# A change to a kernel

A Trainium2 kernel in raw Bass. Each change is traced through the code before it is run; then its result is given, and at the end why.

## The inputs

From the reference program:

~~~python
kernel_name = 'mk_xattn_ffn_d1_seqx_r8_a7a450'
~~~

The reference program's inputs, by name, type and shape:

~~~text
x: float32 [16, 128, 256]
ctx_1024: float32 [16, 128, 128]
L0_xattn_Wq: float32 [256, 2048]
L0_xattn_Wk: float32 [128, 2048]
L0_xattn_Wv: float32 [128, 2048]
L0_xattn_Wo: float32 [2048, 256]
L0_xattn_gq: float32 [128]
L0_xattn_gk: float32 [128]
L0_ffn_w_gate: float32 [1024, 256]
L0_ffn_w_up: float32 [1024, 256]
L0_ffn_w_down: float32 [256, 1024]
L0_ffn_ln_weight: float32 [1024]
~~~

## The kernel

This version passes the check below. Parts that the changes do not touch are left out, as marked.

~~~python
from contextlib import ExitStack
import concourse.bass as bass
from concourse import mybir
from concourse.alu_op_type import AluOpType as ALU
F32 = mybir.dt.float32
F16 = mybir.dt.float16
ACT = mybir.ActivationFunctionType
AX_X = mybir.AxisListType.X
ABSMAX = bass.bass_isa.ReduceOp.absmax
RADD = bass.bass_isa.ReduceOp.add
P = 128
B, SQ, DM = 16, 128, 256
SKV, CD = 128, 128
H, D = 16, 128
INNER = H * D
FF = 1024
KT = DM // P
G, HG = 4, 4
GW = HG * D
NT = B * G
FJ = FF // P
ATT_EPS = 1e-5
LN_EPS = 1e-5
Q_EPS = 1e-5
RMS_EPS = 1e-6
TINY = 1e-15
ROUND = 12582912.0
TOP = 4096.0
H_SCALE = 256.0
Q_SHIFT = 2.0 ** -13
SQ_SHIFT = 2.0 ** -21
K_SCALE = 256.0
P_SCALE = 32768.0
O_SHIFT = 2.0 ** -12
AT_SSQ, AT_TK, AT_S, AT_TP, AT_O, AT_E = 1, 2, 3, 4, 5, 6
AT_T, AT_GU, AT_HT, AT_DN = 1, 2, 5, 6
SLOTS = 4
def build_program(nc, x, ctx, ctxT, wq, wk, wvT, wo, gq, gk, wgT, wuT, wdT, lnw, out):
    stack = ExitStack()
    with stack:
        def sb(name, shape, dt=F32):
            return stack.enter_context(nc.sbuf_tensor(name, shape, dt))
        def pb(name, shape, dt=F32):
            return stack.enter_context(nc.psum_tensor(name, shape, dt))
        def sem(name):
            return stack.enter_context(nc.semaphore(name))
# ... lines 47 to 53 left out
        stage = sb("stage", [P, 6144])
        wq_f = stage[:, 0:KT * INNER].rearrange("p (k n) -> p k n", k=KT)
        wk_f = stage[:, KT * INNER:6144]
# ... lines 57 to 60 left out
        A_f = A_raw[:, :].rearrange("p (h n) -> p h n", h=H)
        wvo = sb("wvo", [P, 6144])
        wvT_f = wvo[:, 0:H * CD].rearrange("p (h c) -> p h c", h=H)
        wo_f = wvo[:, H * CD:6144].rearrange("p (h n) -> p h n", h=H)
# ... lines 65 to 67 left out
        st6 = sb("st6", [P, B, 6])
        mv = sb("mv", [P, B, 2])
        rstd = sb("rstd", [P, B])
        negh = sb("negh", [P, 16])
        amax = sb("amax", [P, 4])
        gmax = sb("gmax", [P, 4])
        scl = sb("scl", [P, 4])
        amaxA = sb("amaxA", [P, 1])
        gmaxA = sb("gmaxA", [P, 1])
# ... lines 77 to 95 left out
        rq = sb("rq", [P, 4, HG])
        smax = sb("smax", [P, 2, HG])
        nbias = sb("nbias", [P, 2, HG])
# ... lines 99 to 104 left out
        hf = phl[:, 0, :, :].rearrange("p a n -> p (a n)").bitcast(F32).rearrange("p (s n) -> p s n", s=2)
        hs = phl[:, 1, :, :].rearrange("p s (a n) -> p s a n", a=2)
        ohl = sb("ohl", [P, 2, 2, GW], F16)
        KQ = pb("KQ", [P, 2 * GW])
        SO = pb("SO", [P, 2 * GW])
        KB, QB = KQ[:, 0:GW], KQ[:, GW:2 * GW]
        SB, OB = SO[:, 0:GW], SO[:, GW:2 * GW]
        TK = pb("TK", [P, 2 * GW], F16)
        TP = pb("TP", [P, 2 * GW], F16)
        EB = pb("EB", [P, 512])
        MB = pb("MB", [P, 512])
        x_in = [sem(f"x_in{i}") for i in range(4)]
        wq_in = sem("wq_in")
        wk_in = sem("wk_in")
        cT_in = sem("cT_in")
# ... lines 120 to 128 left out
        amax_ok = sem("amax_ok")
# ... lines 130 to 132 left out
        hhi_ok = sem("hhi_ok")
        hlo_ok = sem("hlo_ok")
# ... lines 135 to 138 left out
        A_ps = sem("A_ps")
        A_cp = sem("A_cp")
# ... lines 141 to 148 left out
        rk_ok = sem("rk_ok")
        kn_ok = sem("kn_ok")
# ... lines 151 to 153 left out
        kT_ok = sem("kT_ok")
        q_ps = sem("q_ps")
        qhi_ok = sem("qhi_ok")
        qlo_ok = sem("qlo_ok")
# ... lines 158 to 161 left out
        rq_ok = sem("rq_ok")
        s_ps = sem("s_ps")
        smax_ok = sem("smax_ok")
        nb_ok = sem("nb_ok")
        exp_ok = sem("exp_ok")
# ... lines 167 to 171 left out
        pT_ok = sem("pT_ok")
        o_ps = sem("o_ps")
        ohi_ok = sem("ohi_ok")
        olo_ok = sem("olo_ok")
        e_ps = sem("e_ps")
        x1_ok = sem("x1_ok")
        absum = sb("absum", [P, 3])
# ... lines 179 to 192 left out
        fvar = sb("fvar", [P, B])
# ... lines 194 to 197 left out
        def slots(ap, n):
            return ap.rearrange("p (s n) -> p s n", s=n)
# ... lines 200 to 206 left out
        wsum_ok = sem("wsum_ok")
# ... lines 208 to 210 left out
        wc_ok = sem("wc_ok")
        lnr_in = sem("lnr_in")
        f_st = sem("f_st")
        f_va = sem("f_va")
        f_rs = sem("f_rs")
# ... lines 216 to 240 left out
        f_out = sem("f_out")
        stored = [sem(f"stored{i}") for i in range(2)]
        block = stack.enter_context(nc.Block())
        def steps(eng, step, n, last):
            for b in (0, 1):
                for g in range(G):
                    step(b, g)
            with eng.Fori(2, n) as b:
                for g in range(G):
                    step(b, g)
            for s in range(n * G, n * G + last + 1):
                step(s // G, s % G)
        def live(b, g, off, n=NT):
            return not isinstance(b, int) or 0 <= G * b + g - off < n
        def now(b, g):
            return G * b + g if isinstance(b, int) else -1
        def batch(b, g, off):
            return b + (g - off) // G
        def need(eng, s, b, g, off, back=0):
            k = g - off + 1 - back
            if isinstance(b, int):
                if G * b + k > 0:
                    eng.wait_ge(s, G * b + k)
            else:
                eng.wait_ge(s, b * G + k)
        def pairs(matmul, out, left, right, start, stop):
            for n, (i, j) in enumerate(((0, 0), (0, 1), (1, 0))):
                last = matmul(out, lhsT=left(i), rhs=right(j), start=start and n == 0, stop=stop and n == 2)
            return last
        def heads(ap):
            return ap.rearrange("p (h n) -> p h n", h=HG)
        def spread(ap, n):
            return ap.rearrange("p (h a) -> p h a", a=1).to_broadcast([P, HG, n])
        def part(n, c):
            return lambda i: (wks[:, i, c] if n == "k" else wqs[:, i, :, c])
        def group_cols(g):
            return slice(g * GW, (g + 1) * GW)
# ... lines 278 to 282 left out
        splits.append((lambda i: cs[:, i, :, :], c_f[:, :, :], 1))
        SPLIT_AT = {-1: (0, 3), 0: (3, 5), 1: (5, 7), 2: (7, 9), 3: (9, 10), 4: (10, 11)}
        W_SPLIT, CT_SPLIT, C_SPLIT = 9, 10, 11
        @block.sync
        def _(sp):
            for i in range(4):
                sp.dma_start(xs[:, 4 * i:4 * i + 4, :],
                             x[4 * i:4 * i + 4].rearrange("b p n -> p b n")).then_inc(x_in[i], 16)
            sp.dma_start(wk_f, wk).then_inc(wk_in, 16)
            sp.dma_start(wvT_f, wvT.rearrange("(h d) c -> d h c", d=D)).then_inc(wvo_in, 16)
            sp.dma_start(wo_f, wo.rearrange("(h d) n -> d h n", d=D)).then_inc(wvo_in, 16)
            sp.dma_start(c_f, ctx.rearrange("b p n -> p b n")).then_inc(c_in, 16)
            sp.wait_ge(w_lo, W_SPLIT)
            for c, n, w in ((0, KT, wgT), (2048, KT, wuT), (4096, FJ, wdT)):
                sp.dma_start(stage[:, c:c + 2048].rearrange("p (k n) -> p k n", k=n),
                             w.rearrange("(k p) n -> p k n", p=P)).then_inc(ffn_in, 16)
            sp.wait_ge(w_lo, C_SPLIT)
            sp.dma_start(lnr, lnw.to_broadcast([P, FF])).then_inc(lnr_in, 16)
            for t in range(B):
                sp.wait_ge(f_out, t + 1)
                sp.dma_start(out[t], fo[:, t % 2, :]).then_inc(stored[t % 2], 16)
            for i in range(2):
                sp.wait_ge(stored[i], 16 * B // 2)
        @block.gpsimd
        def _(pool):
            pool.memset(ident[:, :], 0.0).then_inc(pchain, 1)
            pool.memset(negh[:, :], -0.5).then_inc(consts, 1)
            pool.memset(ones[:, :], 1.0).then_inc(consts, 1)
            pool.memset(roundc[:, :], ROUND).then_inc(consts, 1)
            pool.wait_ge(pchain, 1)
            pool.affine_select(out=ident[:, :], in_=ident[:, :], compare_op=ALU.not_equal, fill=1.0,
                               base=0, pattern=[[-1, P]], channel_multiplier=1).then_inc(consts, 1)
            pool.wait_ge(consts, 4)
            pool.wait_ge(stats, 1)
            pool.tensor_tensor(rstd[:, :], rstd[:, :], negh[:, 0:B], ALU.pow).then_inc(rstd_ok, 1)
            pool.wait_ge(amax_ok, 1)
            pool.partition_all_reduce(gmax[:, :], amax[:, :], P, ABSMAX).then_inc(gmax_ok, 1)
            def step(b, g):
                if live(b, g, 2):
                    s = (g - 2) % 2
                    need(pool, qse_ok, b, g, 2)
                    need(pool, exp_ok, b, g, 2, 4)
                    pool.tensor_tensor(rq[:, (g - 2) % 4, :], qse[:, s, :], negh[:, 0:HG],
                                       ALU.pow).then_inc(rq_ok, 1)
                    need(pool, khi_ok, b, g, 2)
                    pool.tensor_tensor(khl[:, s, 1, :], kn[:, s, :], khl[:, s, 0, :],
                                       ALU.subtract).then_inc(klo_ok, 1)
                if now(b, g) == 2:
                    pool.wait_ge(Amax_ok, 1)
                    pool.partition_all_reduce(gmaxA[:, :], amaxA[:, :], P, ABSMAX).then_inc(AgM_ok, 1)
                if live(b, g, 4):
                    s = (g - 4) % 2
                    need(pool, phi_ok, b, g, 4)
                    need(pool, pT_ps, b, g, 4, 2)
                    pool.tensor_tensor(phl[:, s, 1, :], pn[:, s, :], phl[:, s, 0, :],
                                       ALU.subtract).then_inc(plo_ok, 1)
                if live(b, g, 0):
                    s = g % 2
                    need(pool, kse_ok, b, g, 0)
                    need(pool, kn_ok, b, g, 0, 2)
                    pool.tensor_tensor(rk[:, s, :], kse[:, s, :], negh[:, 0:HG],
                                       ALU.pow).then_inc(rk_ok, 1)
                    need(pool, qsq_ok, b, g, 0)
                    need(pool, ssq_ps, b, g, 0, 2)
                    pool.tensor_tensor(qshl[:, s, 1, :], qsq[:, s, :], qshl[:, s, 0, :],
                                       ALU.subtract).then_inc(qslo_ok, 1)
                if now(b, g) == NT:
                    pool.wait_ge(wsum_ok, 1)
                    pool.partition_all_reduce(gsum[:, :], absum[:, :], P, RADD).then_inc(wgs_ok, 1)
            steps(pool, step, B, AT_E)
            pool.wait_ge(f_va, 1)
            pool.tensor_tensor(fvar[:, :], fvar[:, :], negh[:, 0:B], ALU.pow).then_inc(f_rs, 1)
            pool.wait_ge(lnr_in, 16)
            def ffn(b, g):
                if live(b, g, 3, B):
                    s, r = (g - 3) % 2, (g - 3) % SLOTS
                    need(pool, f_hh, b, g, 3)
                    need(pool, f_hr, b, g, 3, 2)
                    pool.tensor_tensor(hw[:, s, :], hh[:, s, :], lnr, ALU.mult).then_inc(f_hw, 1)
                    need(pool, f_va2, b, g, 3)
                    need(pool, f_s2, b, g, 3, 4)
                    pool.tensor_tensor(hrr[:, r, :], hva[:, r, :], negh[:, 0:1],
                                       ALU.pow).then_inc(f_rr, 1)
            steps(pool, ffn, B // G, AT_DN)
        @block.scalar
        def _(act):
            act.dma_start(cT_f, ctxT).then_inc(cT_in, 16)
# ... lines 370 to 372 left out
            def copy_scaled(o, i, s):
                return act.activation(o, i, ACT.Copy, scale=s)
            def h_high(b):
                act.wait_ge(h_ok, b + 1)
                if b >= 2:
                    act.wait_ge(hT_ps, b - 1)
                act.copy(hs[:, b % 2, 0, :], hf[:, b % 2, :]).then_inc(hhi_ok, 1)
            def h_out(b):
                act.wait_ge(hT_ps, b + 1)
                bank = (TK, TP)[b % 2]
                act.copy(hT[:, :, :, b * SQ:(b + 1) * SQ],
                         bank[:, 0:512].rearrange("p (a k n) -> p a k n", a=2, k=KT)).then_inc(hT_ok, 1)
            for b in range(B):
                h_high(b)
                if b >= 1:
                    h_out(b - 1)
            h_out(B - 1)
            for i in range(H // 2):
                act.wait_ge(A_ps, i + 1)
                bank = (KB, QB, SB, OB)[i % 4]
                act.copy(A_f[:, 2 * i:2 * i + 2, :],
                         bank.rearrange("p (h n) -> p h n", h=2)).then_inc(A_cp, 1)
            act.wait_ge(scales_ok, 1)
            def split(at):
                for dst, src, n in splits[slice(*SPLIT_AT.get(at, (0, 0)))]:
                    if at == 4:
                        act.wait_ge(c_in, 16)
                    copy_scaled(dst(0), src, scl[:, n:n + 1]).then_inc(w_hi, 1)
            split(-1)
            def step(b, g):
                split(now(b, g) if now(b, g) in range(5) else None)
                if now(b, g) == 4:
                    act.wait_ge(Ascl_ok, 1)
                    copy_scaled(As[:, 0, :, :], A_f, sclA[:, 0:1]).then_inc(A_hi, 1)
                if live(b, g, 0):
                    s = g % 2
                    need(act, q_ps, b, g, 0)
                    need(act, s_ps, b, g, 0, 4)
                    copy_scaled(qhl[:, g, 0, :], QB, gcol[:, 0:1])
                    need(act, qslo_ok, b, g, 0, 2)
                    act.activation(qsq[:, s, :], QB, ACT.Square, scale=SQ_SHIFT)
                    need(act, ssq_ps, b, g, 0, 2)
                    act.activation(qshl[:, s, 0, :], QB, ACT.Square, scale=SQ_SHIFT).then_inc(qsq_ok, 1)
                    need(act, k_ps, b, g, 0)
                    need(act, kse_ok, b, g, 0, 2)
                    for h in range(HG):
                        c = slice(h * D, (h + 1) * D)
                        ins = act.activation(kjunk[:, s, c], KB[:, c], ACT.Square, accum_out=kss[:, s, h:h + 1])
                    ins.then_inc(ksq_ok, 1)
                if live(b, g, AT_O):
                    s = (g - AT_O) % 2
                    need(act, o_ps, b, g, AT_O)
                    need(act, e_ps, b, g, AT_O, 2)
                    act.activation(ohl[:, s, 0, :], OB, ACT.Copy, scale=O_SHIFT).then_inc(ohi_ok, 1)
                if live(b, g, 1):
                    s = (g - 1) % 2
                    need(act, kn_ok, b, g, 1)
                    need(act, kT_ps, b, g, 1, 2)
                    act.copy(khl[:, s, 0, :], kn[:, s, :]).then_inc(khi_ok, 1)
                if live(b, g, AT_S):
                    s = (g - AT_S) % 2
                    need(act, nb_ok, b, g, AT_S)
                    need(act, pn_ok, b, g, AT_S, 2)
                    for h in range(HG):
                        c = slice(h * SKV, (h + 1) * SKV)
                        ins = act.activation(pe[:, s, c], SB[:, c], ACT.Exp,
                                             scale=rq[:, (g - AT_S) % 4, h:h + 1],
                                             bias=nbias[:, s, h:h + 1], accum_out=psm[:, s, h:h + 1])
                    ins.then_inc(exp_ok, 1)
                if NT <= now(b, g) < NT + 6:
                    i = G * b + g - NT
                    c = slice(i * 1024, (i + 1) * 1024)
                    act.wait_ge(wscl_ok, 1)
                    act.activation(stage[:, c], stage[:, c], ACT.Identity, scale=winv[:, i // 2:i // 2 + 1],
                                   bias=roundc[:, 0:1]).then_inc(wr_ok, 1)
            steps(act, step, B, AT_E)
            def ffn(b, g):
                if live(b, g, 3, B):
                    s, r = (g - 3) % 2, (g - 3) % SLOTS
                    need(act, f_hh, b, g, 3)
                    need(act, f_va2, b, g, 3, 4)
                    act.activation(hjunk[:, s, :], hh[:, s, :], ACT.Square,
                                   accum_out=hss[:, r, :]).then_inc(f_sq, 1)
                if live(b, g, AT_GU, B):
                    r = (g - AT_GU) % SLOTS
                    need(act, f_gu, b, g, AT_GU)
                    need(act, f_hh, b, g, AT_GU, 1)
                    act.activation(sil, KQ[:, :], ACT.Silu, scale=xcg[:, r, 0:1]).then_inc(f_sil, 1)
                if live(b, g, 4, B):
                    s, r = (g - 4) % 2, (g - 4) % SLOTS
                    need(act, f_s2, b, g, 4)
                    need(act, f_hq, b, g, 4, 2)
                    act.activation(hr[:, s, :], hw[:, s, :], ACT.Identity, scale=hfa[:, r, :],
                                   bias=roundc[:, 0:1]).then_inc(f_hr, 1)
                if live(b, g, AT_HT, B):
                    s = (g - AT_HT) % 2
                    need(act, f_hT_ps, b, g, AT_HT)
                    need(act, f_y, b, g, AT_HT, 2)
                    act.copy(hqT[:, s, :, :], TP[:, :].rearrange("p (j n) -> p j n", j=FJ)).then_inc(f_hT, 1)
                if live(b, g, 0, B):
                    s, r = g % 2, g % SLOTS
                    need(act, f_sx, b, g, 0)
                    need(act, f_xq, b, g, 0, 2)
                    act.activation(fxr[:, s, :], fx[:, s, :], ACT.Identity, scale=xsc[:, r, :],
                                   bias=roundc[:, 0:1]).then_inc(f_xr, 1)
            steps(act, ffn, B // G, AT_DN)
        @block.vector
        def _(dve):
            count = [0]
            def link(ins):
                count[0] += 1
                ins.then_inc(chain, 1)
                dve.wait_ge(chain, count[0])
# ... lines 486 to 498 left out
            dve.tensor_reduce(amax[:, 1:2], cT_f, axis=AX_X, op=ALU.max, apply_absolute_value=True)
            dve.wait_ge(rstd_ok, 1)
            link(dve.tensor_scalar(rstd[:, :], rstd[:, :], H_SCALE, None, ALU.mult))
            def h_low(b):
                dve.wait_ge(hhi_ok, b + 1)
                dve.tensor_tensor(hs[:, b % 2, 1, :], hf[:, b % 2, :], hs[:, b % 2, 0, :],
                                  ALU.subtract).then_inc(hlo_ok, 1)
            for b in range(B):
                if b >= 2:
                    h_low(b - 2)
                    dve.wait_ge(hlo_ok, b - 1)
                dve.tensor_scalar(hf[:, b % 2, :], xs[:, b, :], mv[:, b, 0:1], rstd[:, b:b + 1],
                                  ALU.subtract, ALU.mult).then_inc(h_ok, 1)
            h_low(B - 2)
            h_low(B - 1)
            dve.wait_ge(wk_in, 16)
            dve.tensor_reduce(amax[:, 2:3], wk_f, axis=AX_X, op=ALU.max, apply_absolute_value=True)
            dve.wait_ge(wq_in, 16)
            dve.tensor_reduce(amax[:, 0:1], stage[:, 0:KT * INNER], axis=AX_X, op=ALU.max,
                              apply_absolute_value=True).then_inc(amax_ok, 1)
            dve.wait_ge(gmax_ok, 1)
            link(dve.tensor_scalar(tmp[:, 0:4], gmax[:, :], TINY, None, ALU.max))
            link(dve.reciprocal(tmp[:, 4:8], tmp[:, 0:4]))
# ... lines 522 to 527 left out
            def split(at):
                lo, hi = SPLIT_AT.get(at, (0, 0))
                for i in range(lo, hi):
                    dst, src, n = splits[i]
                    dve.wait_ge(w_hi, i + 1)
                    dve.scalar_tensor_tensor(out=dst(1), in0=src, scalar=scl[:, n:n + 1], in1=dst(0),
                                             op0=ALU.mult, op1=ALU.subtract).then_inc(w_lo, 1)
            split(-1)
            def setup(s):
                split(s)
                if s == 1:
                    dve.wait_ge(A_cp, H // 2)
                    dve.tensor_reduce(amaxA[:, :], A_raw[:, :], axis=AX_X, op=ALU.max,
                                      apply_absolute_value=True).then_inc(Amax_ok, 1)
                if s == 3:
                    dve.wait_ge(AgM_ok, 1)
                    link(dve.tensor_scalar(gmaxA[:, :], gmaxA[:, :], TINY, None, ALU.max))
                    link(dve.reciprocal(sclA[:, :], gmaxA[:, :]))
                    link(dve.tensor_scalar(sclA[:, :], sclA[:, :], TOP, None, ALU.mult))
                    link(dve.tensor_scalar(osc[:, :], scl[:, 1:2], sclA[:, :], P_SCALE * O_SHIFT,
                                           ALU.mult, ALU.mult))
                    dve.reciprocal(osc[:, :], osc[:, :]).then_inc(Ascl_ok, 1)
                if s == 5:
                    dve.wait_ge(A_hi, 1)
                    dve.scalar_tensor_tensor(out=As[:, 1, :, :], in0=A_f, scalar=sclA[:, 0:1],
                                             in1=As[:, 0, :, :], op0=ALU.mult, op1=ALU.subtract).then_inc(A_lo, 1)
            def step(b, g):
# ... lines 555 to 565 left out
                if live(b, g, 4):
# ... lines 567 to 569 left out
                    dve.scalar_tensor_tensor(out=heads(pn[:, s, :]), in0=heads(pe[:, s, :]), scalar=P_SCALE,
                                             in1=spread(rinv[:, s, :], SKV), op0=ALU.mult,
                                             op1=ALU.mult).then_inc(pn_ok, 1)
                    need(dve, pn_ok, b, g, 4)
                    need(dve, pT_ps, b, g, 4, 2)
                    dve.tensor_copy(phl[:, s, 0, :], pn[:, s, :]).then_inc(phi_ok, 1)
                if live(b, g, 0):
                    s = g % 2
                    need(dve, qsq_ok, b, g, 0)
                    dve.scalar_tensor_tensor(out=qhl[:, g, 1, :], in0=QB, scalar=gcol[:, 0:1],
                                             in1=qhl[:, g, 0, :], op0=ALU.mult,
                                             op1=ALU.subtract).then_inc(qlo_ok, 1)
                    need(dve, ksq_ok, b, g, 0)
                    need(dve, rk_ok, b, g, 0, 2)
                    dve.tensor_scalar(kse[:, s, :], kss[:, s, :], epsk[:, 0:1], 2.0 ** -23,
                                      ALU.add, ALU.mult).then_inc(kse_ok, 1)
                if live(b, g, AT_O):
                    s = (g - AT_O) % 2
                    need(dve, ohi_ok, b, g, AT_O)
                    dve.scalar_tensor_tensor(out=ohl[:, s, 1, :], in0=OB, scalar=O_SHIFT,
                                             in1=ohl[:, s, 0, :], op0=ALU.mult,
                                             op1=ALU.subtract).then_inc(olo_ok, 1)
                if live(b, g, AT_TK):
                    s = (g - AT_TK) % 2
                    need(dve, kT_ps, b, g, AT_TK)
                    need(dve, s_ps, b, g, AT_TK, 2)
                    dve.tensor_copy(kT[:, s, :, :], TK[:, :].rearrange("p (a n) -> p a n", a=2)).then_inc(kT_ok, 1)
                if live(b, g, AT_S):
                    s, r = (g - AT_S) % 2, (g - AT_S) % 4
                    need(dve, s_ps, b, g, AT_S)
                    dve.tensor_reduce(smax[:, s, :], heads(SB), axis=AX_X, op=ALU.max).then_inc(smax_ok, 1)
                    need(dve, smax_ok, b, g, AT_S)
                    need(dve, rq_ok, b, g, AT_S)
                    need(dve, exp_ok, b, g, AT_S, 2)
                    dve.scalar_tensor_tensor(out=nbias[:, s, :], in0=smax[:, s, :], scalar=-1.0,
                                             in1=rq[:, r, :], op0=ALU.mult, op1=ALU.mult).then_inc(nb_ok, 1)
                if live(b, g, 0):
                    s = g % 2
                    need(dve, rk_ok, b, g, 0)
# ... lines 609 to 622 left out
                if (g - AT_E - 1) % G == G - 1 and live(b, g, AT_E + 1):
                    bb = batch(b, g, AT_E + 1)
                    dve.wait_ge(x1_ok, bb + 1)
                    dve.bn_stats(st6[:, bb, :], xs[:, bb, :]).then_inc(f_st, 1)
                i = now(b, g) - NT
                if i == 0:
                    dve.wait_ge(ffn_in, 48)
                    for n in range(3):
                        ins = dve.tensor_reduce(absum[:, n:n + 1], stage[:, n * 2048:(n + 1) * 2048], axis=AX_X,
                                                op=ALU.add, apply_absolute_value=True)
                    ins.then_inc(wsum_ok, 1)
                    dve.wait_ge(wgs_ok, 1)
                    link(dve.tensor_scalar(wmean[:, :], gsum[:, :], 1.0 / (DM * FF), 1e-5, ALU.mult, ALU.max))
                    dve.reciprocal(winv[:, :], wmean[:, :]).then_inc(wscl_ok, 1)
                if 0 <= i < 6:
                    c = slice(i * 1024, (i + 1) * 1024)
                    dve.wait_ge(wr_ok, i + 1)
                    link(dve.tensor_scalar(stage[:, c], stage[:, c], -ROUND, -1.0, ALU.add, ALU.max))
                    dve.tensor_scalar(tern[:, c], stage[:, c], 1.0, None, ALU.min).then_inc(wc_ok, 1)
            steps(dve, step, B, AT_E + 1)
            dve.wait_ge(f_st, B)
            for b in range(B):
                ins = dve.bn_aggr(mv[:, b, :], st6[:, b, :])
            link(ins)
            dve.tensor_scalar(fvar[:, :], mv[:, :, 1], LN_EPS, None, ALU.add).then_inc(f_va, 1)
            dve.wait_ge(f_rs, 1)
            def ffn(b, g):
                if live(b, g, 4, B):
                    s, r = (g - 4) % 2, (g - 4) % SLOTS
                    need(dve, f_hw, b, g, 4)
                    dve.tensor_reduce(ham[:, r, :], hw[:, s, :], axis=AX_X, op=ALU.max,
# ... lines 654 to 726 left out
                if live(b, g, 4, B):
                    s = (g - 4) % 2
                    need(dve, f_hr, b, g, 4)
                    need(dve, f_hT_ps, b, g, 4, 2)
                    dve.tensor_scalar(hq[:, s, :], hr[:, s, :], -ROUND, None, ALU.add).then_inc(f_hq, 1)
            steps(dve, ffn, B // G, AT_DN)
        @block.tensor
        def _(te):
            te.wait_ge(consts, 4)
# ... lines 736 to 743 left out
                        ins = te.transpose(bank[:, c:c + P], hs[:, b % 2, a, k * P:(k + 1) * P], ident[:, :])
                ins.then_inc(hT_ps, 1)
            te.wait_ge(wvo_in, 32)
            for i in range(H // 2):
                if i >= 4:
                    te.wait_ge(A_cp, i - 3)
                bank = (KB, QB, SB, OB)[i % 4]
                for j in range(2):
                    ins = te.matmul(bank[:, j * DM:(j + 1) * DM], lhsT=wvT_f[:, 2 * i + j, :],
                                    rhs=wo_f[:, 2 * i + j, :], start=True, stop=True)
                ins.then_inc(A_ps, 1)
            te.wait_ge(hT_ok, B)
            te.wait_ge(A_cp, H // 2)
            def step(b, g):
                if live(b, g, 0):
                    if now(b, g) in range(G):
# ... lines 760 to 764 left out
                    for h in range(HG):
                        c = slice((g * HG + h) * D, (g * HG + h + 1) * D)
                        for k in range(KT):
                            ins = pairs(te.matmul, QB[:, h * SQ:(h + 1) * SQ], lambda i: wqs[:, i, k, c],
                                        lambda j: hT[:, j, k, tok], k == 0, k == KT - 1)
                    ins.then_inc(q_ps, 1)
                    need(te, kn_ok, b, g, 0, 1)
                    pairs(te.matmul, KB, lambda i: cTs[:, i, tok],
                          lambda j: wks[:, j, g * GW:(g + 1) * GW], True, True).then_inc(k_ps, 1)
                if live(b, g, AT_E):
                    gi, s = (g - AT_E) % G, (g - AT_E) % 2
                    if now(b, g) == AT_E:
                        te.wait_ge(A_lo, 1)
# ... lines 778 to 821 left out
                    ins.then_inc(pT_ps, 1)
                if live(b, g, AT_SSQ):
                    s = (g - AT_SSQ) % 2
                    need(te, qslo_ok, b, g, AT_SSQ)
                    need(te, qse_ok, b, g, AT_SSQ, 1)
                    for h in range(HG):
                        for a in range(2):
                            ins = te.matmul(MB[:, h:h + 1], lhsT=qshl[:, s, a, h * P:(h + 1) * P],
                                            rhs=ones[:, 0:1], start=a == 0, stop=a == 1)
                    ins.then_inc(ssq_ps, 1)
            steps(te, step, B, AT_E)
            te.wait_ge(wc_ok, 6)
            def ffn(b, g):
                if live(b, g, AT_GU, B):
                    s = (g - AT_GU) % 2
                    need(te, f_xT, b, g, AT_GU)
                    need(te, f_hh, b, g, AT_GU, 1)
                    for banks, w in ((KQ, wgq), (SO, wuq)):
                        for i in range(2):
                            for k in range(KT):
                                ins = te.matmul(banks[:, i * 512:(i + 1) * 512], lhsT=fxT[:, s, k, :],
                                                rhs=w[:, k, i * 512:(i + 1) * 512],
                                                start=k == 0, stop=k == KT - 1)
                    ins.then_inc(f_gu, 1)
                if live(b, g, AT_HT, B):
                    s = (g - AT_HT) % 2
                    need(te, f_hq, b, g, AT_HT)
                    need(te, f_hT, b, g, AT_HT, 1)
                    for j in range(FJ):
                        ins = te.transpose(TP[:, j * P:(j + 1) * P], hq[:, s, j * P:(j + 1) * P], ident[:, :])
                    ins.then_inc(f_hT_ps, 1)
                if live(b, g, AT_T, B):
                    s = (g - AT_T) % 2
                    need(te, f_xq, b, g, AT_T)
                    need(te, f_xT, b, g, AT_T, 1)
                    for k in range(KT):
                        ins = te.transpose(TK[:, k * P:(k + 1) * P], fxq[:, s, k * P:(k + 1) * P], ident[:, :])
                    ins.then_inc(f_xT_ps, 1)
                if live(b, g, AT_DN, B):
                    s = (g - AT_DN) % 2
                    need(te, f_hT, b, g, AT_DN)
                    need(te, f_out, b, g, AT_DN, 1)
                    for j in range(FJ):
                        ins = te.matmul(EB[:, 0:DM], lhsT=hqT[:, s, j, :], rhs=wdq[:, j, :],
                                        start=j == 0, stop=j == FJ - 1)
                    ins.then_inc(f_y, 1)
            steps(te, ffn, B // G, AT_DN)
_OUT = (B, SQ, DM)
def kernel(x, ctx_1024, L0_xattn_Wq, L0_xattn_Wk, L0_xattn_Wv, L0_xattn_Wo, L0_xattn_gq, L0_xattn_gk,
           L0_ffn_w_gate, L0_ffn_w_up, L0_ffn_w_down, L0_ffn_ln_weight):
    import numpy as np
    import concourse.bacc as bacc
    from concourse.bass_utils import run_bass_kernel_spmd
    nc = bacc.Bacc("TRN2", target_bir_lowering=False, num_devices=1)
    ctx = np.asarray(ctx_1024)
    arrays = {
        "x": np.asarray(x),
        "ctx": ctx,
        "ctxT": ctx.transpose(2, 0, 1).reshape(CD, B * SKV),
        "wq": np.asarray(L0_xattn_Wq),
        "wk": np.asarray(L0_xattn_Wk),
        "wvT": np.asarray(L0_xattn_Wv).T,
        "wo": np.asarray(L0_xattn_Wo),
        "gq": np.asarray(L0_xattn_gq).reshape(D, 1),
        "gk": np.asarray(L0_xattn_gk).reshape(D, 1),
        "wgT": np.asarray(L0_ffn_w_gate).T,
        "wuT": np.asarray(L0_ffn_w_up).T,
        "wdT": np.asarray(L0_ffn_w_down).T,
        "lnw": np.asarray(L0_ffn_ln_weight).reshape(1, FF),
    }
    arrays = {f"in_{k}": np.ascontiguousarray(v) for k, v in arrays.items()}
    args = [nc.dram_tensor(k, v.shape, mybir.dt.from_np(v.dtype), kind="ExternalInput").ap()
            for k, v in arrays.items()]
    args.append(nc.dram_tensor("out_0", _OUT, F32, kind="ExternalOutput").ap())
    build_program(nc, *args)
    r = run_bass_kernel_spmd(nc, [arrays], core_ids=[0])
    return r.results[0]["out_0"]
~~~

## The check

Each version is built for the chip and then run in the instruction-level simulator with its race detector on. The run must end, and the outputs must be finite and agree with the reference within bounds. A version can fail by a data race, a semaphore race, a deadlock, NaN or inf, wrong values, a read of memory that it has not written, or a refusal by the build. The simulator fills memory that was never written with NaN and refuses most reads of bytes that still belong to an earlier tile. The race detector takes semaphore waits and drains, with what follows from them, as order. Queue order serves between TensorE's matmuls and transposes, except in the row-tile case below; on another engine it does not order a compute instruction's write after an earlier compute instruction's read, whatever the distance. It also counts as data races, when nothing orders them, two engines on one PSUM bank and 32-partition quadrant, reads included; two matmuls from different row tiles of one tiling mode into one bank and quadrant; and two Pool instructions in which different Q7 cores both read or both write the same 16 partitions, the cores being counted from each operand's start partition. A wait on an engine's compute instruction covers its earlier compute instructions. Most reads of SBUF or PSUM bytes last written under another tensor's name are refused, padding included.

## Change 1, to the kernel above

~~~diff
--- before.py
+++ after.py
@@ -34,6 +34,9 @@
 O_SHIFT = 2.0 ** -12
 AT_SSQ, AT_TK, AT_S, AT_TP, AT_O, AT_E = 1, 2, 3, 4, 5, 6
 AT_T, AT_GU, AT_HT, AT_DN = 1, 2, 5, 6
+FFN_AT = NT + AT_O - AT_GU
+PREP_AT = NT - G
+W_CHUNKS = 12
 SLOTS = 4
 def build_program(nc, x, ctx, ctxT, wq, wk, wvT, wo, gq, gk, wgT, wuT, wdT, lnw, out):
     stack = ExitStack()
@@ -70,6 +73,7 @@
         rstd = sb("rstd", [P, B])
         negh = sb("negh", [P, 16])
         amax = sb("amax", [P, 4])
+        wmax = sb("wmax", [P, W_CHUNKS])
         gmax = sb("gmax", [P, 4])
         scl = sb("scl", [P, 4])
         amaxA = sb("amaxA", [P, 1])
@@ -113,6 +117,7 @@
         TP = pb("TP", [P, 2 * GW], F16)
         EB = pb("EB", [P, 512])
         MB = pb("MB", [P, 512])
+        A_banks = (SB, OB, EB[:, :], MB[:, :], KB, QB)
         x_in = [sem(f"x_in{i}") for i in range(4)]
         wq_in = sem("wq_in")
         wk_in = sem("wk_in")
@@ -241,15 +246,23 @@
         f_out = sem("f_out")
         stored = [sem(f"stored{i}") for i in range(2)]
         block = stack.enter_context(nc.Block())
-        def steps(eng, step, n, last):
-            for b in (0, 1):
+        def straight(step, lo, hi):
+            for s in range(lo, hi):
+                step(s // G, s % G)
+        def steps(eng, step, ffn):
+            straight(step, 0, 2 * G)
+            with eng.Fori(2, B - 1) as b:
                 for g in range(G):
                     step(b, g)
-            with eng.Fori(2, n) as b:
+            straight(step, NT - G, FFN_AT)
+            for s in range(G):
+                step((FFN_AT + s) // G, (FFN_AT + s) % G)
+                ffn(0, s)
+            straight(ffn, G, 2 * G)
+            with eng.Fori(2, B // G) as b:
                 for g in range(G):
-                    step(b, g)
-            for s in range(n * G, n * G + last + 1):
-                step(s // G, s % G)
+                    ffn(b, g)
+            straight(ffn, B, B + AT_DN)
         def live(b, g, off, n=NT):
             return not isinstance(b, int) or 0 <= G * b + g - off < n
         def now(b, g):
@@ -283,6 +296,7 @@
         splits.append((lambda i: cs[:, i, :, :], c_f[:, :, :], 1))
         SPLIT_AT = {-1: (0, 3), 0: (3, 5), 1: (5, 7), 2: (7, 9), 3: (9, 10), 4: (10, 11)}
         W_SPLIT, CT_SPLIT, C_SPLIT = 9, 10, 11
+        ln_parts = (slice(0, B - 1), slice(B - 1, B))
         @block.sync
         def _(sp):
             for i in range(4):
@@ -315,6 +329,10 @@
             pool.wait_ge(consts, 4)
             pool.wait_ge(stats, 1)
             pool.tensor_tensor(rstd[:, :], rstd[:, :], negh[:, 0:B], ALU.pow).then_inc(rstd_ok, 1)
+            for b in range(B):
+                pool.wait_ge(hhi_ok, b + 1)
+                pool.tensor_tensor(hs[:, b % 2, 1, :], hf[:, b % 2, :], hs[:, b % 2, 0, :],
+                                   ALU.subtract).then_inc(hlo_ok, 1)
             pool.wait_ge(amax_ok, 1)
             pool.partition_all_reduce(gmax[:, :], amax[:, :], P, ABSMAX).then_inc(gmax_ok, 1)
             def step(b, g):
@@ -324,6 +342,8 @@
                     need(pool, exp_ok, b, g, 2, 4)
                     pool.tensor_tensor(rq[:, (g - 2) % 4, :], qse[:, s, :], negh[:, 0:HG],
                                        ALU.pow).then_inc(rq_ok, 1)
+                if live(b, g, 2):
+                    s = (g - 2) % 2
                     need(pool, khi_ok, b, g, 2)
                     pool.tensor_tensor(khl[:, s, 1, :], kn[:, s, :], khl[:, s, 0, :],
                                        ALU.subtract).then_inc(klo_ok, 1)
@@ -342,18 +362,23 @@
                     need(pool, kn_ok, b, g, 0, 2)
                     pool.tensor_tensor(rk[:, s, :], kse[:, s, :], negh[:, 0:HG],
                                        ALU.pow).then_inc(rk_ok, 1)
+                if live(b, g, 0):
+                    s = g % 2
                     need(pool, qsq_ok, b, g, 0)
                     need(pool, ssq_ps, b, g, 0, 2)
                     pool.tensor_tensor(qshl[:, s, 1, :], qsq[:, s, :], qshl[:, s, 0, :],
                                        ALU.subtract).then_inc(qslo_ok, 1)
-                if now(b, g) == NT:
-                    pool.wait_ge(wsum_ok, 1)
+                if now(b, g) == PREP_AT:
+                    pool.wait_ge(wsum_ok, 3)
                     pool.partition_all_reduce(gsum[:, :], absum[:, :], P, RADD).then_inc(wgs_ok, 1)
-            steps(pool, step, B, AT_E)
-            pool.wait_ge(f_va, 1)
-            pool.tensor_tensor(fvar[:, :], fvar[:, :], negh[:, 0:B], ALU.pow).then_inc(f_rs, 1)
-            pool.wait_ge(lnr_in, 16)
             def ffn(b, g):
+                for i, c in enumerate(ln_parts):
+                    if now(b, g) == i * G:
+                        pool.wait_ge(f_va, i + 1)
+                        pool.tensor_tensor(fvar[:, c], fvar[:, c], negh[:, c], ALU.pow).then_inc(f_rs, 1)
+                if now(b, g) == 3:
+                    pool.wait_ge(lnr_in, 16)
+                    pool.wait_ge(wc_ok, 6)
                 if live(b, g, 3, B):
                     s, r = (g - 3) % 2, (g - 3) % SLOTS
                     need(pool, f_hh, b, g, 3)
@@ -363,7 +388,7 @@
                     need(pool, f_s2, b, g, 3, 4)
                     pool.tensor_tensor(hrr[:, r, :], hva[:, r, :], negh[:, 0:1],
                                        ALU.pow).then_inc(f_rr, 1)
-            steps(pool, ffn, B // G, AT_DN)
+            steps(pool, step, ffn)
         @block.scalar
         def _(act):
             act.dma_start(cT_f, ctxT).then_inc(cT_in, 16)
@@ -387,11 +412,12 @@
                 if b >= 1:
                     h_out(b - 1)
             h_out(B - 1)
-            for i in range(H // 2):
-                act.wait_ge(A_ps, i + 1)
-                bank = (KB, QB, SB, OB)[i % 4]
-                act.copy(A_f[:, 2 * i:2 * i + 2, :],
-                         bank.rearrange("p (h n) -> p h n", h=2)).then_inc(A_cp, 1)
+            def wvo_out(lo, hi):
+                for i in range(lo, hi):
+                    act.wait_ge(A_ps, i + 1)
+                    act.copy(A_f[:, 2 * i:2 * i + 2, :],
+                             A_banks[i % 6].rearrange("p (h n) -> p h n", h=2)).then_inc(A_cp, 1)
+            wvo_out(0, 2)
             act.wait_ge(scales_ok, 1)
             def split(at):
                 for dst, src, n in splits[slice(*SPLIT_AT.get(at, (0, 0)))]:
@@ -399,6 +425,7 @@
                         act.wait_ge(c_in, 16)
                     copy_scaled(dst(0), src, scl[:, n:n + 1]).then_inc(w_hi, 1)
             split(-1)
+            wvo_out(2, 8)
             def step(b, g):
                 split(now(b, g) if now(b, g) in range(5) else None)
                 if now(b, g) == 4:
@@ -413,6 +440,8 @@
                     act.activation(qsq[:, s, :], QB, ACT.Square, scale=SQ_SHIFT)
                     need(act, ssq_ps, b, g, 0, 2)
                     act.activation(qshl[:, s, 0, :], QB, ACT.Square, scale=SQ_SHIFT).then_inc(qsq_ok, 1)
+                if live(b, g, 0):
+                    s = g % 2
                     need(act, k_ps, b, g, 0)
                     need(act, kse_ok, b, g, 0, 2)
                     for h in range(HG):
@@ -439,13 +468,12 @@
                                              scale=rq[:, (g - AT_S) % 4, h:h + 1],
                                              bias=nbias[:, s, h:h + 1], accum_out=psm[:, s, h:h + 1])
                     ins.then_inc(exp_ok, 1)
-                if NT <= now(b, g) < NT + 6:
-                    i = G * b + g - NT
+                if PREP_AT < now(b, g) <= PREP_AT + 6:
+                    i = G * b + g - PREP_AT - 1
                     c = slice(i * 1024, (i + 1) * 1024)
                     act.wait_ge(wscl_ok, 1)
                     act.activation(stage[:, c], stage[:, c], ACT.Identity, scale=winv[:, i // 2:i // 2 + 1],
                                    bias=roundc[:, 0:1]).then_inc(wr_ok, 1)
-            steps(act, step, B, AT_E)
             def ffn(b, g):
                 if live(b, g, 3, B):
                     s, r = (g - 3) % 2, (g - 3) % SLOTS
@@ -475,7 +503,7 @@
                     need(act, f_xq, b, g, 0, 2)
                     act.activation(fxr[:, s, :], fx[:, s, :], ACT.Identity, scale=xsc[:, r, :],
                                    bias=roundc[:, 0:1]).then_inc(f_xr, 1)
-            steps(act, ffn, B // G, AT_DN)
+            steps(act, step, ffn)
         @block.vector
         def _(dve):
             count = [0]
@@ -499,23 +527,20 @@
             dve.tensor_reduce(amax[:, 1:2], cT_f, axis=AX_X, op=ALU.max, apply_absolute_value=True)
             dve.wait_ge(rstd_ok, 1)
             link(dve.tensor_scalar(rstd[:, :], rstd[:, :], H_SCALE, None, ALU.mult))
-            def h_low(b):
-                dve.wait_ge(hhi_ok, b + 1)
-                dve.tensor_tensor(hs[:, b % 2, 1, :], hf[:, b % 2, :], hs[:, b % 2, 0, :],
-                                  ALU.subtract).then_inc(hlo_ok, 1)
             for b in range(B):
                 if b >= 2:
-                    h_low(b - 2)
                     dve.wait_ge(hlo_ok, b - 1)
                 dve.tensor_scalar(hf[:, b % 2, :], xs[:, b, :], mv[:, b, 0:1], rstd[:, b:b + 1],
                                   ALU.subtract, ALU.mult).then_inc(h_ok, 1)
-            h_low(B - 2)
-            h_low(B - 1)
-            dve.wait_ge(wk_in, 16)
-            dve.tensor_reduce(amax[:, 2:3], wk_f, axis=AX_X, op=ALU.max, apply_absolute_value=True)
-            dve.wait_ge(wq_in, 16)
-            dve.tensor_reduce(amax[:, 0:1], stage[:, 0:KT * INNER], axis=AX_X, op=ALU.max,
-                              apply_absolute_value=True).then_inc(amax_ok, 1)
+                i = b - (B - W_CHUNKS)
+                if i >= 0:
+                    n = (8 + i) % W_CHUNKS
+                    dve.wait_ge(*((wk_in, 16) if n >= 8 else (wq_in, 16)))
+                    ins = dve.tensor_reduce(wmax[:, n:n + 1], stage[:, n * 512:(n + 1) * 512], axis=AX_X,
+                                            op=ALU.max, apply_absolute_value=True)
+            link(ins)
+            dve.tensor_reduce(amax[:, 0:1], wmax[:, 0:8], axis=AX_X, op=ALU.max)
+            dve.tensor_reduce(amax[:, 2:3], wmax[:, 8:12], axis=AX_X, op=ALU.max).then_inc(amax_ok, 1)
             dve.wait_ge(gmax_ok, 1)
             link(dve.tensor_scalar(tmp[:, 0:4], gmax[:, :], TINY, None, ALU.max))
             link(dve.reciprocal(tmp[:, 4:8], tmp[:, 0:4]))
@@ -535,7 +560,7 @@
             split(-1)
             def setup(s):
                 split(s)
-                if s == 1:
+                if s == 2:
                     dve.wait_ge(A_cp, H // 2)
                     dve.tensor_reduce(amaxA[:, :], A_raw[:, :], axis=AX_X, op=ALU.max,
                                       apply_absolute_value=True).then_inc(Amax_ok, 1)
@@ -570,6 +595,8 @@
                     dve.scalar_tensor_tensor(out=heads(pn[:, s, :]), in0=heads(pe[:, s, :]), scalar=P_SCALE,
                                              in1=spread(rinv[:, s, :], SKV), op0=ALU.mult,
                                              op1=ALU.mult).then_inc(pn_ok, 1)
+                if live(b, g, 4):
+                    s = (g - 4) % 2
                     need(dve, pn_ok, b, g, 4)
                     need(dve, pT_ps, b, g, 4, 2)
                     dve.tensor_copy(phl[:, s, 0, :], pn[:, s, :]).then_inc(phi_ok, 1)
@@ -579,10 +606,23 @@
                     dve.scalar_tensor_tensor(out=qhl[:, g, 1, :], in0=QB, scalar=gcol[:, 0:1],
                                              in1=qhl[:, g, 0, :], op0=ALU.mult,
                                              op1=ALU.subtract).then_inc(qlo_ok, 1)
+                if live(b, g, AT_S):
+                    s, r = (g - AT_S) % 2, (g - AT_S) % 4
+                    need(dve, s_ps, b, g, AT_S)
+                    dve.tensor_reduce(smax[:, s, :], heads(SB), axis=AX_X, op=ALU.max).then_inc(smax_ok, 1)
+                if live(b, g, 0):
+                    s = g % 2
                     need(dve, ksq_ok, b, g, 0)
                     need(dve, rk_ok, b, g, 0, 2)
                     dve.tensor_scalar(kse[:, s, :], kss[:, s, :], epsk[:, 0:1], 2.0 ** -23,
                                       ALU.add, ALU.mult).then_inc(kse_ok, 1)
+                if live(b, g, AT_S):
+                    s, r = (g - AT_S) % 2, (g - AT_S) % 4
+                    need(dve, smax_ok, b, g, AT_S)
+                    need(dve, rq_ok, b, g, AT_S)
+                    need(dve, exp_ok, b, g, AT_S, 2)
+                    dve.scalar_tensor_tensor(out=nbias[:, s, :], in0=smax[:, s, :], scalar=-1.0,
+                                             in1=rq[:, r, :], op0=ALU.mult, op1=ALU.mult).then_inc(nb_ok, 1)
                 if live(b, g, AT_O):
                     s = (g - AT_O) % 2
                     need(dve, ohi_ok, b, g, AT_O)
@@ -594,15 +634,6 @@
                     need(dve, kT_ps, b, g, AT_TK)
                     need(dve, s_ps, b, g, AT_TK, 2)
                     dve.tensor_copy(kT[:, s, :, :], TK[:, :].rearrange("p (a n) -> p a n", a=2)).then_inc(kT_ok, 1)
-                if live(b, g, AT_S):
-                    s, r = (g - AT_S) % 2, (g - AT_S) % 4
-                    need(dve, s_ps, b, g, AT_S)
-                    dve.tensor_reduce(smax[:, s, :], heads(SB), axis=AX_X, op=ALU.max).then_inc(smax_ok, 1)
-                    need(dve, smax_ok, b, g, AT_S)
-                    need(dve, rq_ok, b, g, AT_S)
-                    need(dve, exp_ok, b, g, AT_S, 2)
-                    dve.scalar_tensor_tensor(out=nbias[:, s, :], in0=smax[:, s, :], scalar=-1.0,
-                                             in1=rq[:, r, :], op0=ALU.mult, op1=ALU.mult).then_inc(nb_ok, 1)
                 if live(b, g, 0):
                     s = g % 2
                     need(dve, rk_ok, b, g, 0)
@@ -624,29 +655,33 @@
                     bb = batch(b, g, AT_E + 1)
                     dve.wait_ge(x1_ok, bb + 1)
                     dve.bn_stats(st6[:, bb, :], xs[:, bb, :]).then_inc(f_st, 1)
-                i = now(b, g) - NT
-                if i == 0:
+                if now(b, g) in (5, 6, 7):
+                    n = now(b, g) - 5
                     dve.wait_ge(ffn_in, 48)
-                    for n in range(3):
-                        ins = dve.tensor_reduce(absum[:, n:n + 1], stage[:, n * 2048:(n + 1) * 2048], axis=AX_X,
-                                                op=ALU.add, apply_absolute_value=True)
-                    ins.then_inc(wsum_ok, 1)
+                    dve.tensor_reduce(absum[:, n:n + 1], stage[:, n * 2048:(n + 1) * 2048], axis=AX_X,
+                                      op=ALU.add, apply_absolute_value=True).then_inc(wsum_ok, 1)
+                if now(b, g) == PREP_AT:
                     dve.wait_ge(wgs_ok, 1)
                     link(dve.tensor_scalar(wmean[:, :], gsum[:, :], 1.0 / (DM * FF), 1e-5, ALU.mult, ALU.max))
                     dve.reciprocal(winv[:, :], wmean[:, :]).then_inc(wscl_ok, 1)
-                if 0 <= i < 6:
+                if PREP_AT + 2 <= now(b, g) < PREP_AT + 8:
+                    i = now(b, g) - PREP_AT - 2
                     c = slice(i * 1024, (i + 1) * 1024)
                     dve.wait_ge(wr_ok, i + 1)
                     link(dve.tensor_scalar(stage[:, c], stage[:, c], -ROUND, -1.0, ALU.add, ALU.max))
                     dve.tensor_scalar(tern[:, c], stage[:, c], 1.0, None, ALU.min).then_inc(wc_ok, 1)
-            steps(dve, step, B, AT_E + 1)
-            dve.wait_ge(f_st, B)
-            for b in range(B):
-                ins = dve.bn_aggr(mv[:, b, :], st6[:, b, :])
-            link(ins)
-            dve.tensor_scalar(fvar[:, :], mv[:, :, 1], LN_EPS, None, ALU.add).then_inc(f_va, 1)
-            dve.wait_ge(f_rs, 1)
             def ffn(b, g):
+                for i, c in enumerate(ln_parts):
+                    if now(b, g) == i * G:
+                        dve.wait_ge(f_st, c.stop)
+                        for t in range(c.start, c.stop):
+                            ins = dve.bn_aggr(mv[:, t, :], st6[:, t, :])
+                        link(ins)
+                        dve.tensor_scalar(fvar[:, c], mv[:, c, 1], LN_EPS, None, ALU.add).then_inc(f_va, 1)
+                    if now(b, g) == i * (2 * G - 1):
+                        dve.wait_ge(f_rs, i + 1)
+                if now(b, g) == 0:
+                    dve.wait_ge(q_ps, NT)
                 if live(b, g, 4, B):
                     s, r = (g - 4) % 2, (g - 4) % SLOTS
                     need(dve, f_hw, b, g, 4)
@@ -729,7 +764,7 @@
                     need(dve, f_hr, b, g, 4)
                     need(dve, f_hT_ps, b, g, 4, 2)
                     dve.tensor_scalar(hq[:, s, :], hr[:, s, :], -ROUND, None, ALU.add).then_inc(f_hq, 1)
-            steps(dve, ffn, B // G, AT_DN)
+            steps(dve, step, ffn)
         @block.tensor
         def _(te):
             te.wait_ge(consts, 4)
@@ -745,11 +780,10 @@
                 ins.then_inc(hT_ps, 1)
             te.wait_ge(wvo_in, 32)
             for i in range(H // 2):
-                if i >= 4:
-                    te.wait_ge(A_cp, i - 3)
-                bank = (KB, QB, SB, OB)[i % 4]
+                if i >= 6:
+                    te.wait_ge(A_cp, i - 5)
                 for j in range(2):
-                    ins = te.matmul(bank[:, j * DM:(j + 1) * DM], lhsT=wvT_f[:, 2 * i + j, :],
+                    ins = te.matmul(A_banks[i % 6][:, j * DM:(j + 1) * DM], lhsT=wvT_f[:, 2 * i + j, :],
                                     rhs=wo_f[:, 2 * i + j, :], start=True, stop=True)
                 ins.then_inc(A_ps, 1)
             te.wait_ge(hT_ok, B)
@@ -768,6 +802,8 @@
                             ins = pairs(te.matmul, QB[:, h * SQ:(h + 1) * SQ], lambda i: wqs[:, i, k, c],
                                         lambda j: hT[:, j, k, tok], k == 0, k == KT - 1)
                     ins.then_inc(q_ps, 1)
+                if live(b, g, 0):
+                    tok = bass.ds(b * SKV, SKV)
                     need(te, kn_ok, b, g, 0, 1)
                     pairs(te.matmul, KB, lambda i: cTs[:, i, tok],
                           lambda j: wks[:, j, g * GW:(g + 1) * GW], True, True).then_inc(k_ps, 1)
@@ -829,9 +865,17 @@
                             ins = te.matmul(MB[:, h:h + 1], lhsT=qshl[:, s, a, h * P:(h + 1) * P],
                                             rhs=ones[:, 0:1], start=a == 0, stop=a == 1)
                     ins.then_inc(ssq_ps, 1)
-            steps(te, step, B, AT_E)
-            te.wait_ge(wc_ok, 6)
             def ffn(b, g):
+                if now(b, g) == AT_T:
+                    te.wait_ge(kT_ok, NT)
+                if now(b, g) == AT_GU:
+                    te.wait_ge(wc_ok, 6)
+                    for s in (kn_ok, qlo_ok, exp_ok, olo_ok):
+                        te.wait_ge(s, NT)
+                if now(b, g) == AT_HT:
+                    te.wait_ge(pT_ok, NT)
+                if now(b, g) == AT_DN:
+                    te.wait_ge(x1_ok, B)
                 if live(b, g, AT_GU, B):
                     s = (g - AT_GU) % 2
                     need(te, f_xT, b, g, AT_GU)
@@ -865,7 +909,7 @@
                         ins = te.matmul(EB[:, 0:DM], lhsT=hqT[:, s, j, :], rhs=wdq[:, j, :],
                                         start=j == 0, stop=j == FJ - 1)
                     ins.then_inc(f_y, 1)
-            steps(te, ffn, B // G, AT_DN)
+            steps(te, step, ffn)
 _OUT = (B, SQ, DM)
 def kernel(x, ctx_1024, L0_xattn_Wq, L0_xattn_Wk, L0_xattn_Wv, L0_xattn_Wo, L0_xattn_gq, L0_xattn_gk,
            L0_ffn_w_gate, L0_ffn_w_up, L0_ffn_w_down, L0_ffn_ln_weight):
~~~

### Trace

1. Hunks in order.
- Constants `FFN_AT = 64+5-2 = 67`, `PREP_AT = 60`, `W_CHUNKS = 12`; new `wmax` [128,12]; `A_banks` of six PSUM banks.
- `steps` runs attention and FFN together; `ln_parts` splits the FFN statistics into 0..14 and 15.
- Pool: takes over the low half of `hs`; `wsum_ok` 3 at step 60; `fvar` in two parts; `wc_ok` 6 at ffn 3.
- Scalar: `wvo_out` in two pieces; weight rounding at steps 61..66.
- Vector: chunked maxima, `setup` A reduction moved from s=1 to s=2, smax and nbias moved up, `absum` at steps 5..7, ternary at 62..67, two-part LN.
- Tensor: six A banks, PSUM handover waits in `ffn`.

2. Low half on Pool. For b, Pool waits `hhi_ok` b+1, reads `hf[b%2]` and `hs[b%2,0]`, writes `hs[b%2,1]`. Could it overwrite what the transposes of b-2 read? `h_high(b)` first does `act.wait_ge(hT_ps, b - 1)`, and `hhi_ok` b+1 follows it, so no. Vector rewrites `hf` at b=2 after `hlo_ok` 1, and at b=15 after 14, which is index 13. Scalar's read of that slot precedes `hhi_ok`. Operands are SBUF, both legal for Pool, each starting at partition 0, so each core keeps its own partitions.

3. Later writes to `phl`, which these views share. Vector's first `phl` copy comes long after `gmax_ok`, which Pool signals after all sixteen low halves. That closes the new Pool read of `hf`.

4. Chunk maxima. b=4 gives i=0, n=8, columns 4096:4608, wait `wk_in`; b=7 gives n=11; b=8 gives n=0 with `wq_in`; b=15 gives n=7, ending at 4096. All twelve columns are written. `link(ins)` waits for the last and so for the earlier ones before `wmax[:, 0:8]` and `[:, 8:12]` are read. The inputs are already absolute values. `amax_ok` sits on the last write.

5. A banks. Tensor i=0..5 uses SB, OB, EB, MB, KB, QB; i=6 waits `A_cp` 1 and reuses SB; i=7 waits 2 and reuses OB. Scalar's `wvo_out(0,2)` gives both before `scales_ok`. The transposes used TK and TP, so EB and MB are idle. Before step 0 Tensor waits `A_cp` 8, which clears all six. `scales_ok` needs Vector and Pool only, no A copy: no cycle.

6. Is `setup(2)` early enough? Pool at step 2 waits `Amax_ok` before it computes `rk` for index 2. Vector needs `rk_ok` 3 in its step 2 for `kn`. If `setup` were called after that need, the two would wait on each other. The call itself is in left-out lines of `step`. It stays in the same place as before, and nothing printed puts it after the `rk_ok` need. Called at the start, it needs `A_cp` 8 and `w_hi` 9, both reachable: Scalar splits 7..8 at the start of its step 2. This stays an open risk.

7. Moved smax. At step s Vector now waits `s_ps` for s-3 before `kse(s)`. Tensor's printed k(s) needs `kn_ok` of s-1, from Vector's previous step; S of s-3 uses `kT`, copied at step s-1. SB is read by smax, then by exp only after `nb_ok`. nbias needs `rq_ok` for s-3, made by Pool at step s-1. None of these asks for Vector's later work in step s.

8. Weight preparation. SP loads FFN weights after `w_lo` 9; Vector sums at steps 5, 6, 7 after `ffn_in` 48, giving `wsum_ok` 3. At step 60 Pool waits 3 and reduces; Vector waits `wgs_ok` at the end of its step 60, after the `kse` Pool needs. Scalar rewrites `stage` chunk 0 at 61 after `wscl_ok`, which follows all sums. Vector i=0 at 62 waits `wr_ok` 1, i=5 at 67 waits 6. Step 60 is straight-line, since the dynamic loop ends with b=14, so every `now` test fires.
Whether `tern` overlays an attention buffer still read at 62 or 63 depends on left-out lines; no printed line shows it.

9. Loop totals. `step` runs 0..7, 8..59, 60..66, then 67..70. `AT_E` ends at 69 and the last bn_stats at 4*15+10 = 70. `ffn` runs 0..3, 4..7, 8..15, 16..21; offset 6 reaches batch 15 at 21. The lost trip 22 had no printed live work.

10. LN halves. Vector ffn 0 waits `f_st` 15; batch 14 arrives at step 66. Part two, at ffn 4, waits 16, given at step 70, already issued after ffn 2. Pool matches with `f_va` 1 and 2 at ffn 0 and 4. Vector waits `f_rs` 1 at ffn 0 and 2 at ffn 7, before batch 15. Column slices are disjoint, and `negh[:, 15:16]` exists.

11. PSUM handover. TK: ffn 1 follows step 68, and `kT_ok` 64 clears Vector's read. KQ and SO: ffn 2 waits `kn_ok`, `qlo_ok`, `exp_ok`, `olo_ok` at 64. `qlo_ok` follows `qsq_ok`, which covers Scalar's reads of QB; `kn` follows `ksq_ok`; `olo_ok` follows `ohi_ok`; exp follows smax. TP waits `pT_ok`, EB waits `x1_ok` 16.

12. Could these waits hang? `olo_ok` 64 comes from Vector step 68, needing Scalar step 68 and Tensor's O at step 68, all ahead of Tensor ffn 2. Vector ffn 0 needs Pool ffn 0, and Pool steps up to 67 need only steps up to 67 elsewhere. No ring forms.

13. SBUF overlap in the FFN. Pool's first `hw` write waits `wc_ok` 6; Scalar's first `fxr` follows `f_sx`, issued by Vector after step 67 and all ternary writes. `dve.wait_ge(q_ps, NT)` guards the first FFN input against projection reads. Further aliases are unseen.

14. Weighing. The riskiest new access is Tensor's FFN write into KQ and SO while attention drains; the four waits for `NT` close it. What remains is the unseen place of `setup` and unseen aliases. The forecast is that the version passes.

Verdict before the run: it passes the check (chance of passing: 75 in 100).

### Result

The version passed the check.

## Why change 1 passed

A near version failed with a data race:

~~~text
RaceCondition: Single-core race (core 0)
WRITE(wvo) without proper synchronization with prior op READ(wvo) which is PE instruction #100, but this WRITE is only synchronized with PE instructions through #99.
Prior Instruction I-2751 :  PE Matmult wait:S[A_cp]>=1 out=[dt.float32@SO_set:[[1024, 128], [1, 256]]] in=[dt.float32@wvo_set+4096:[[6144, 128], [1, 256]], dt.float32@wvo_set+1024:[[6144, 128], [1, 128]]] start_tensor_calc=True stop_tensor_calc=True tile_size=(128, 128) tile_position=(0, 0) 
[cut]
~~~

From that version to this one (the hunks that bear on the fault; 3 others are left out):

~~~diff
--- before.py
+++ after.py
@@ -425,8 +426,6 @@
                     copy_scaled(dst(0), src, scl[:, n:n + 1]).then_inc(w_hi, 1)
             split(-1)
-            wvo_out(0, 4)
+            wvo_out(2, 8)
             def step(b, g):
-                if now(b, g) == 1:
-                    wvo_out(4, 8)
                 split(now(b, g) if now(b, g) in range(5) else None)
                 if now(b, g) == 4:
@@ -781,14 +780,13 @@
                 ins.then_inc(hT_ps, 1)
             te.wait_ge(wvo_in, 32)
-            def wvo(lo, hi):
-                for i in range(lo, hi):
-                    if i >= 4:
-                        te.wait_ge(A_cp, i - 3)
-                    for j in range(2):
-                        ins = te.matmul(A_banks[i % 4][:, j * DM:(j + 1) * DM], lhsT=wvT_f[:, 2 * i + j, :],
-                                        rhs=wo_f[:, 2 * i + j, :], start=True, stop=True)
-                    ins.then_inc(A_ps, 1)
-            wvo(0, 4)
+            for i in range(H // 2):
+                if i >= 6:
+                    te.wait_ge(A_cp, i - 5)
+                for j in range(2):
+                    ins = te.matmul(A_banks[i % 6][:, j * DM:(j + 1) * DM], lhsT=wvT_f[:, 2 * i + j, :],
+                                    rhs=wo_f[:, 2 * i + j, :], start=True, stop=True)
+                ins.then_inc(A_ps, 1)
             te.wait_ge(hT_ok, B)
+            te.wait_ge(A_cp, H // 2)
             def step(b, g):
                 if live(b, g, 0):
@@ -810,6 +808,4 @@
                     pairs(te.matmul, KB, lambda i: cTs[:, i, tok],
                           lambda j: wks[:, j, g * GW:(g + 1) * GW], True, True).then_inc(k_ps, 1)
-                if now(b, g) == 0:
-                    wvo(4, 8)
                 if live(b, g, AT_E):
                     gi, s = (g - AT_E) % G, (g - AT_E) % 2
~~~

The easiest place to break was `wvo`. The A matmuls read it through `wvT_f` and `wo_f`, and the near version's message shows that something later writes the same tensor. The reader it names has `wvo_set+1024` and `wvo_set+4096`. 1024 is 8·128 and 4096 is 2048 + 8·256, so this is head 8: i = 4, j = 0, the matmul with `wait:S[A_cp]>=1`.

The near version issued it in `wvo(4, 8)`, after the `k_ps` matmuls of step 0. The write was ordered only through PE instruction #99. The message does not print the writer. A buffer laid over `wvo` and written by work of step 0 that waits on `q_ps` or `k_ps` is likely, but the views are left out.

Here all eight pairs are issued before `step`. `te.wait_ge(A_cp, H // 2)` also stands before step 0, so any `q_ps` or `k_ps` increment comes after every read of `wvo`. Scalar's `wvo_out(2, 8)` waits for `A_ps` 8 before its own `step`, which covers its later writes too.

The rule that decides is the checker's, as the message states it: a write must be ordered after the earlier read. The FFN handover also holds, through the `NT` waits before KQ and SO are reused.

The trace in hindsight. Step 5 decided it: it quotes the `A_cp` 8 wait before step 0, but for the six banks only. It never asks who overwrites `wvo`, the hazard that the near version hit; the trace ranked KQ and SO as riskiest instead.

Step 5 is false in "`scales_ok` needs Vector and Pool only". Pool's `gmax` follows sixteen waits on `hhi_ok`, which Scalar gives, and Scalar's `h_high` waits on Tensor's `hT_ps`. All of that precedes `wvo_out(0, 2)`, so no cycle results.

Steps 6, 8 and 13 rested on left-out lines: the place of `setup`, the overlay of `tern`, and the first FFN writes. The pass settles these for the checker; a run on a chip is not run.

To carry over. When matmuls that read a buffer are moved relative to the first loop step, check that the last of those reads is complete before any increment that later writers of that buffer wait on, not only that the PSUM banks are free.
